# A change to a kernel

A Trainium2 kernel in Tile. Each change is traced through the code before it is run; then its result is given, and at the end why.

## The inputs

The reference program's inputs, by name, type and shape:

~~~text
x: float32 [4, 128, 96, 96]
L0_conv_in_proj_w: float32 [512, 32]
L0_conv_in_proj_b: float32 [512]
L0_conv_dw_w: float32 [256, 1, 5]
L0_conv_ssm_in_w: float32 [32, 256]
L0_conv_ssm_delta_w: float32 [32, 256]
L0_conv_ssm_delta_b: float32 [32]
L0_conv_ssm_b_w: float32 [32, 256]
L0_conv_ssm_b_b: float32 [32]
L0_conv_ssm_c_w: float32 [32, 256]
L0_conv_ssm_c_b: float32 [32]
L0_conv_ssm_d: float32 [32]
L0_conv_ssm_out_w: float32 [256, 32]
L0_conv_mix_w: float32 [256, 64]
L0_conv_mix_b: float32 [256]
L0_conv_out_proj_w: float32 [128, 256]
L0_conv_out_proj_b: float32 [128]
L0_conv_fuse_w: float32 [128, 512]
L0_conv_fuse_b: float32 [128]
~~~

## The kernel

This version passes the check below.

~~~python
from contextlib import ExitStack
import concourse.bass as bass
import concourse.tile as tile
from concourse import mybir
from concourse._compat import with_exitstack
from concourse.masks import make_identity
F32 = mybir.dt.float32
AF = mybir.ActivationFunctionType
ALU = mybir.AluOpType
P = 128
B, DIM, HH, WW = 4, 128, 96, 96
L = HH * WW
HID, MH, K = 256, 32, 5
GN_GROUPS, GN_EPS = 32, 1e-5
DMIN, DMAX = 0.999, 0.9999
PAD = K // 2
R = 4
LN = 16
NS = HH // LN
N = LN * WW // R
M = WW // R
LAG = 12
UB = 8
@with_exitstack
def conv_preact_kernel(
    ctx: ExitStack,
    tc: tile.TileContext,
    xr: bass.AP,
    xs: bass.AP,
    in_wT: bass.AP,
    in_b: bass.AP,
    dw_v: bass.AP,
    dw_c: bass.AP,
    proj_wT: bass.AP,
    proj_b: bass.AP,
    ssm_d: bass.AP,
    ssm_out_wT: bass.AP,
    mix_w: bass.AP,
    mix_b: bass.AP,
    out_w: bass.AP,
    out_b: bass.AP,
    fuse_wT: bass.AP,
    fuse_b: bass.AP,
    out: bass.AP,
):
    nc = tc.nc
    wp = ctx.enter_context(tc.tile_pool(name="weights", bufs=1))
    big = ctx.enter_context(tc.tile_pool(name="big", bufs=1))
    sp = ctx.enter_context(tc.tile_pool(name="stats", bufs=2))
    ps = ctx.enter_context(tc.tile_pool(name="psum", bufs=1, space=bass.MemoryType.PSUM))
    acc = big.tile([P, HH, R, M], F32, name="acc")
    accf = acc.rearrange("p h r m -> p (h r m)")
    x_in = [big.tile([P, R, N + 1], F32, name=f"x_in{s}") for s in range(2)]
    phases = [
        (b, order, dirs)
        for b in range(B)
        for order, dirs in (("V", ((0, 2), (1, 3))), ("H", ((2, 0), (3, 1))))
    ]
    units = []
    for ph, (b, order, dirs) in enumerate(phases):
        for st in range(NS):
            for p in range(R):
                for s in range(2):
                    units.append(
                        {
                            "b": b,
                            "order": order,
                            "lay": dirs[s][0],
                            "dir": dirs[s][1],
                            "st": st,
                            "step": ph * NS + st,
                            "p": p,
                            "s": s,
                            "k": 2 * p + s,
                            "id": f"{ph}_{st}_{p}_{s}",
                        }
                    )
    NU = len(units)
    def psx(name):
        return ps.tile([P, 512], F32, tag="x", bufs=5, name=name)
    gmean = wp.tile([P, P], F32, name="gmean")
    per = DIM // GN_GROUPS
    nc.gpsimd.memset(gmean, 1.0 / per)
    for base, step, mult in ((0, -per, 1), (per - 1, per, -1)):
        nc.gpsimd.affine_select(
            out=gmean,
            in_=gmean,
            compare_op=ALU.is_ge,
            fill=0.0,
            base=base,
            pattern=[[step, GN_GROUPS], [0, per]],
            channel_multiplier=mult,
        )
    gmask = wp.tile([P, 4], F32, name="gmask")
    nc.gpsimd.memset(gmask, 1.0)
    for base, step, mult in ((0, -MH, 1), (MH - 1, MH, -1)):
        nc.gpsimd.affine_select(
            out=gmask,
            in_=gmask,
            compare_op=ALU.is_ge,
            fill=0.0,
            base=base,
            pattern=[[step, 4]],
            channel_multiplier=mult,
        )
    eps = wp.tile([P, 1], F32, name="eps")
    nc.gpsimd.memset(eps, GN_EPS)
    SC = 384
    NSC = L // SC
    stats = {}
    def stats_of(b):
        if b not in stats:
            stats[b] = sp.tile([P, NSC, 6], F32, tag="bn", name=f"bn_{b}")
        return stats[b]
    def stats_finish(b):
        mv = sp.tile([P, 2], F32, tag="mv", name=f"mv_{b}")
        nc.vector.bn_aggr(mv, stats[b].rearrange("p c s -> p (c s)"))
        yield
        pm = psx(f"pm_{b}")
        nc.tensor.matmul(pm[:, 0:1], gmean, mv[:, 0:1], start=True, stop=True)
        norm = sp.tile([P, 2], F32, tag="norm", name=f"norm_{b}")
        nc.vector.tensor_copy(norm[:, 0:1], pm[:, 0:1])
        dev = sp.tile([P, 1], F32, tag="dev", name=f"dev_{b}")
        nc.vector.tensor_sub(dev, mv[:, 0:1], norm[:, 0:1])
        ex = sp.tile([P, 1], F32, tag="ex", name=f"ex_{b}")
        nc.vector.scalar_tensor_tensor(ex, dev, dev, mv[:, 1:2], ALU.mult, ALU.add)
        gm4 = sp.tile([P, 4], F32, tag="gm4", name=f"gm4_{b}")
        nc.vector.tensor_scalar_mul(gm4, gmask, norm[:, 0:1])
        yield
        pv = psx(f"pv_{b}")
        nc.tensor.matmul(pv[:, 0:1], gmean, ex, start=True, stop=True)
        std = sp.tile([P, 1], F32, tag="std", name=f"std_{b}")
        nc.scalar.activation(std, pv[:, 0:1], AF.Sqrt, bias=eps)
        nc.vector.reciprocal(norm[:, 1:2], std)
        wn = sp.tile([P, P], F32, tag="wn", name=f"wn_{b}")
        nc.vector.tensor_scalar_mul(wn, w_in, norm[:, 1:2])
        yield
        pb = psx(f"pbn_{b}")
        nc.tensor.matmul(pb[:, 0:4], wn, gm4, start=True, stop=True)
        bn = sp.tile([P, 4], F32, tag="bnorm", name=f"bnorm_{b}")
        nc.vector.tensor_sub(bn, b_in, pb[:, 0:4])
        nc.vector.tensor_scalar_mul(bn[:, 2:4], bn[:, 2:4], 0.5)
        bs = sp.tile([P, 2, 4], F32, tag="bsilu", name=f"bsilu_{b}")
        for q in range(R):
            for g in range(4):
                nc.gpsimd.tensor_copy(
                    bs[32 * q : 32 * q + 32, :, g], bn[32 * g : 32 * g + 32, 0:2]
                )
        stats[b] = (wn, bn, bs)
    b0 = phases[0][0]
    for c in range(NSC):
        part = accf[:, bass.ts(c, SC)]
        nc.sync.dma_start(part, xr[b0, :, bass.ts(c, SC)])
        nc.vector.bn_stats(stats_of(b0)[:, c, :], part)
    def load_front(step, s):
        if step * UB < NU:
            un = units[step * UB + s]
            nc.sync.dma_start(
                x_in[s][0:64, :, :],
                xs[un["b"], un["lay"], 0:64, :, bass.ds(un["st"] * N, N + 1)],
            )
    def gate_at(un):
        return (un["p"] + PAD) % R, (un["p"] + PAD) // R
    def load_gate(i):
        if i < NU:
            un = units[i]
            q, _ = gate_at(un)
            nc.sync.dma_start(
                x_in[un["s"]][64:P, q, :],
                xs[un["b"], un["lay"], 64:P, q, bass.ds(un["st"] * N, N + 1)],
            )
    for s in range(2):
        load_front(0, s)
    for i in range(UB):
        load_gate(i)
    def load(src, shape, name, pool=wp):
        t = pool.tile(shape, F32, tag=name, name=name)
        nc.scalar.dma_start(t, src)
        return t
    w_in = load(in_wT, [P, P], "w_in")
    b_in = load(in_b, [P, 4], "b_in")
    w_tap = load(dw_c, [P, K], "w_tap")
    w_proj = load(proj_wT, [P, 2, 4 * MH], "w_proj")
    b_proj = load(proj_b, [P, 2], "b_proj")
    d_sb = load(ssm_d, [P, 1], "d_sb")
    w_so = load(ssm_out_wT, [P, HID], "w_so")
    nc.vector.tensor_scalar_mul(b_proj[64:P, 0:1], b_proj[64:P, 0:1], 0.5)
    nc.vector.tensor_scalar_mul(
        w_proj[:, :, 2 * MH : 3 * MH], w_proj[:, :, 2 * MH : 3 * MH], 0.5
    )
    band = wp.tile([P, 2, R, 2, 4, 32], F32, name="band")
    w_fin = wp.tile([P, 4, 2, P], F32, name="w_fin")
    b_fin = wp.tile([P, 1], F32, name="b_fin")
    with tc.tile_pool(name="prep", bufs=1) as pp:
        w_dw = load(dw_v, [P, 2, 4, 8], "w_dw", pp)
        id32 = pp.tile([P, 32], F32, name="id32")
        ident = pp.tile([P, P], F32, name="ident")
        make_identity(nc, ident)
        for q in range(R):
            r = slice(32 * q, 32 * q + 32)
            nc.gpsimd.tensor_copy(id32[r, :], ident[r, r])
        for j in range(2):
            for p in range(R):
                for k in range(2):
                    for g in range(4):
                        m = R * k - p + R - 1
                        nc.gpsimd.tensor_scalar_mul(
                            band[:, j, p, k, g, :], id32, w_dw[:, j, g, m : m + 1]
                        )
        w_out = load(out_w, [P, HID], "w_out", pp)
        w_fuse = load(fuse_wT, [P, 4, P], "w_fuse", pp)
        b_mix = load(mix_b, [P, 2], "b_mix", pp)
        b_out = load(out_b, [P, 1], "b_out", pp)
        b_fuse = load(fuse_b, [P, 1], "b_fuse", pp)
        w_mix = pp.tile([P, 2, P], F32, name="w_mix")
        nc.gpsimd.memset(w_mix, 0.0)
        gm = HID // 4
        for g in range(4):
            r = (g % 2) * gm
            nc.scalar.dma_start(
                w_mix[r : r + gm, g // 2, r : r + gm], mix_w[g * gm : (g + 1) * gm, :]
            )
        w_of = pp.tile([P, 4, 2, P], F32, name="w_of")
        for d in range(4):
            for j in range(2):
                pt = psx(f"pof_{d}_{j}")
                nc.tensor.matmul(
                    pt[:, :P], w_out[:, bass.ts(j, P)], w_fuse[:, d, :], start=True, stop=True
                )
                nc.scalar.copy(w_of[:, d, j, :], pt[:, :P])
        for d in range(4):
            for j in range(2):
                pt = psx(f"pfin_{d}_{j}")
                nc.tensor.matmul(
                    pt[:, :P], w_mix[:, j, :], w_of[:, d, j, :], start=True, stop=True
                )
                nc.scalar.mul(w_fin[:, d, j, :], pt[:, :P], 0.5)
        pb = psx("pb")
        terms = [(w_of[:, d, j, :], b_mix[:, j : j + 1]) for d in range(4) for j in range(2)]
        terms += [(w_fuse[:, d, :], b_out) for d in range(4)]
        for i, (lhsT, rhs) in enumerate(terms):
            nc.tensor.matmul(
                pb[:, 0:1], lhsT, rhs, start=(i == 0), stop=(i == len(terms) - 1)
            )
        nc.vector.tensor_add(b_fin, pb[:, 0:1], b_fuse)
    wk = ctx.enter_context(tc.tile_pool(name="work", bufs=2))
    def stats_chunk(b, c):
        t = wk.tile([P, SC], F32, tag="xs", name=f"xs_{b}_{c}")
        nc.sync.dma_start(t, xr[b, :, bass.ts(c, SC)])
        nc.vector.bn_stats(stats_of(b)[:, c, :], t)
    def mm(o, col, lhsT, rhs, start, stop):
        r = slice(32 * col, 32 * col + 32)
        nc.tensor.matmul(o[r, : rhs.shape[-1]], lhsT, rhs, start=start, stop=stop,
                         skip_group_check=True)
    def by_taps(s, j):
        return s == 0 and j == 1
    sils = {}
    def rows(i, bi):
        front = gate = None
        if i is not None:
            step, k = divmod(i, UB)
            s, g = divmod(k, 4)
            un = units[step * UB + s]
            wn, bn, bsil = stats[un["b"]]
            if g == 0:
                sils[step, s] = wk.tile(
                    [P, 2, 4, N + 1], F32, tag=f"sil{s}", name=f"sil_{step}_{s}"
                )
            sil = sils[step, s]
            pf = [psx(f"pf_{i}_{j}") for j in range(2)]
            front = (un, wn, bsil, s, g, sil, pf)
        if bi is not None:
            bu = units[bi]
            gwn, gbn, _ = stats[bu["b"]]
            pg = [psx(f"pg_{bu['id']}_{j}") for j in range(2)]
            gate = (bu, gwn, gbn, pg)
        for c in range(4):
            if front:
                for j in range(2):
                    r = slice(32 * j, 32 * j + 32)
                    m, q = (c, g) if by_taps(s, j) else (g, c)
                    mm(pf[j], c, wn[r, 32 * m : 32 * m + 32], x_in[s][r, q, :], True, True)
            if gate:
                q, off = gate_at(bu)
                for j in range(2):
                    r = slice(64 + 32 * j, 96 + 32 * j)
                    mm(pg[j], c, gwn[r, 32 * c : 32 * c + 32],
                       x_in[bu["s"]][r, q, off : off + N], True, True)
        if gate:
            pz = ps.tile([P, 2, 512], F32, tag="z", name=f"pz_{bu['id']}")
            z = scans[bu["step"]][1]
            for c in range(4):
                for j in range(2):
                    r = slice(64 * j + 32 * bu["s"], 64 * j + 32 * bu["s"] + 32)
                    mm(pz[:, j, :], c, w_so[r, 128 * j + 32 * c : 128 * j + 32 * c + 32],
                       z[r, bu["p"], :], True, True)
        if gate:
            gv = wk.tile([P, 2, N], F32, tag="gv", name=f"gv_{bu['id']}")
            for j in range(2):
                nc.scalar.activation(
                    gv[:, j, :], pg[j][:, :N], AF.Tanh, bias=gbn[:, 2 + j : 3 + j], scale=0.5
                )
            load_gate(bi + UB)
            nc.vector.tensor_add(pz[:, :, :N], pz[:, :, :N], bu["u"])
            nc.vector.scalar_tensor_tensor(gv, gv, 1.0, pz[:, :, :N], ALU.add, ALU.mult)
            bu["v"] = gv
        if front:
            for j in range(2):
                nc.scalar.activation(
                    sil[:, j, g, :],
                    pf[j][:, : N + 1],
                    AF.Silu,
                    bias=bn[:, j : j + 1] if by_taps(s, j) else bsil[:, j, g : g + 1],
                )
            if g == 3:
                for j in range(2):
                    if un["st"] == 0:
                        r = (slice(0, P), slice(0, 2)) if by_taps(s, j) else (slice(0, 64), slice(0, 4))
                        nc.gpsimd.memset(sil[r[0], j, r[1], 0:1], 0.0)
                    if un["st"] == NS - 1:
                        r = (slice(0, P), slice(2, 4)) if by_taps(s, j) else (slice(64, P), slice(0, 4))
                        nc.gpsimd.memset(sil[r[0], j, r[1], N : N + 1], 0.0)
                load_front(step + 1, s)
    def conv(un, j):
        sil = sils[un["step"], un["s"]]
        pc = psx(f"pc_{un['id']}_{j}")
        for k in range(2):
            for g in range(4):
                mm(pc, g, band[:, j, un["p"], k, g, :], sil[:, j, g, k : k + N], k == 0, k == 1)
        nc.scalar.copy(un["u"][:, j, :], pc[:, :N])
    def new_u(un):
        un["u"] = wk.tile([P, 2, N], F32, tag="u", bufs=LAG + 1, name=f"u_{un['id']}")
    def taps(un, ks):
        sil, j = sils[un["step"], un["s"]], 1
        if 0 in ks:
            un["pt"] = psx(f"pt_{un['id']}")
        for k in ks:
            off, q = divmod(un["p"] + k, R)
            src, part = sil[:, j, q, off : off + N], un["pt"][:, :N]
            if k == 0:
                nc.scalar.activation(part, src, AF.Copy, scale=w_tap[:, 0:1])
            else:
                nc.vector.scalar_tensor_tensor(
                    un["u"][:, j, :] if k == K - 1 else part,
                    src,
                    w_tap[:, k : k + 1],
                    part,
                    ALU.mult,
                    ALU.add,
                )
    scans = {}
    qb, qc, qa, qs = (slice(MH * i, MH * (i + 1)) for i in range(4))
    def proj(i, which):
        un = units[i]
        step, p = un["step"], un["p"]
        if step not in scans:
            scans[step] = [
                wk.tile([P, N, R], F32, tag="t0", name=f"t0_{step}").rearrange("p n r -> p r n"),
                wk.tile([P, R, N], F32, tag="t1", name=f"t1_{step}"),
            ]
        ta, tb = scans[step]
        pp = ps.tile([P, 512], F32, tag="p", name=f"pp_{un['id']}_{which}")
        cols = (qb, qb, qa, qa) if which == 0 else (qc, qc, qs, qs)
        for j in range(2):
            for c in range(4):
                mm(pp, c, w_proj[:, j, cols[c]], units[i + c % 2]["u"][:, j, :], j == 0, j == 1)
        if which == 0:
            nc.scalar.activation(ta[:, p, :], pp[:, :N], AF.Tanh, bias=b_proj[:, 0:1])
            a = ta[64:P, p, :]
            half = (DMAX - DMIN) / 2
            nc.gpsimd.tensor_scalar(a, a, half, DMIN + half, ALU.mult, ALU.add)
            nc.gpsimd.tensor_scalar(a, a, 0.9999, 0.0001, ALU.min, ALU.max)
        else:
            nc.scalar.activation(
                tb[0:64, p, :], pp[0:64, :N], AF.Tanh, bias=b_proj[0:64, 1:2]
            )
            nc.scalar.activation(tb[64:P, p, :], pp[64:P, :N], AF.Copy, scale=d_sb[64:P, :])
            un["pp"] = pp
    def products(i):
        un = units[i]
        (ta, tb), p, pp = scans[un["step"]], un["p"], un["pp"]
        nc.vector.tensor_mul(ta[0:64, p, :], pp[64:P, :N], ta[0:64, p, :])
    def scan(step, part):
        ta = scans[step][0]
        seq = ta.rearrange("p r n -> p (n r)")
        r = bass.ts(part, R * N // 2)
        if part:
            init = ta[0:64, R - 1, N // 2 - 1 : N // 2]
        elif units[step * UB]["st"] == 0:
            init = 0.0
        else:
            init = scans[step - 1][0][0:64, R - 1, N - 1 : N]
        nc.vector.tensor_tensor_scan(
            seq[0:64, r], seq[64:P, r], seq[0:64, r], init, ALU.mult, ALU.add
        )
    def outputs(step, p):
        ta, tb = scans[step]
        nc.vector.tensor_mul(tb[0:64, p, :], tb[0:64, p, :], ta[0:64, p, :])
        nc.vector.tensor_add(tb[64:P, p, :], tb[0:64, p, :], tb[64:P, p, :])
        nc.gpsimd.tensor_copy(tb[0:64, p, :], tb[64:P, p, :])
    def accumulate(bu):
        b, s, p, st = bu["b"], bu["s"], bu["p"], bu["st"]
        py = psx(f"py_{bu['id']}")
        for j in range(2):
            for c in range(4):
                mm(py, c, w_fin[:, bu["dir"], j, 32 * c : 32 * c + 32], bu["v"][:, j, :],
                   j == 0, j == 1)
        y = py[:, :N]
        if s:
            y, p, st = y[:, ::-1], R - 1 - p, NS - 1 - st
        if bu["order"] == "V":
            part = acc.rearrange("p (m q) r c -> p m q r c", q=R)[
                :, :, p, :, bass.ds(st * LN // R, LN // R)
            ]
            y = y.rearrange("p (c r m) -> p m r c", r=R, m=M)
            nc.vector.tensor_add(part, y, part)
            return
        part = acc[:, bass.ts(st, LN), p, :]
        y = y.rearrange("p (h m) -> p h m", m=M)
        if s == 0:
            nc.vector.scalar_tensor_tensor(part, y, b_fin, part, ALU.add, ALU.add)
        else:
            nc.vector.tensor_add(part, y, part)
        if bu["st"] >= NS // 2 and bu["p"] == R - 1:
            r = bass.ts(st, LN * WW)
            nc.sync.dma_start(out[b, :, r], accf[:, r])
            if b + 1 < B:
                nc.sync.dma_start(accf[:, r], xr[b + 1, :, r])
    later = []
    def unit(t):
        bi, k = t - LAG, t % UB
        un = units[t] if t < NU else None
        if t % 2 and 0 <= t - 3 < NU:
            products(t - 3)
        if t % 2 and 0 <= t - 11 < NU:
            d = units[t - 11]
            outputs(d["step"], d["p"])
        if un and k % 2 == 0:
            taps(un, range(1, K))
        rows(t + UB if t + UB < NU else None, bi if 0 <= bi < NU else None)
        if un:
            conv(un, 0)
            if k % 2:
                conv(un, 1)
        if 0 <= bi - 1 < NU:
            accumulate(units[bi - 1])
        if later:
            next(later[0], None)
        if un and un["order"] == "V" and k % 2 == 0 and un["b"] + 1 < B:
            stats_chunk(un["b"] + 1, (un["st"] * UB + k) // 2)
            if un["st"] == NS - 1 and k == UB - 2:
                later[:] = [stats_finish(un["b"] + 1)]
        if k in (1, 2) and 0 <= t // UB - 1 < NU // UB:
            scan(t // UB - 1, k - 1)
        if k % 2 and un:
            proj(t - 1, 0)
        elif k % 2 == 0 and 2 <= t <= NU:
            proj(t - 2, 1)
        if t + 1 < NU:
            new_u(units[t + 1])
            if k % 2:
                taps(units[t + 1], [0])
    for _ in stats_finish(b0):
        pass
    for i in range(UB):
        rows(i, None)
    new_u(units[0])
    taps(units[0], [0])
    with tc.manual_schedule(
        engines={nc.tensor.engine, nc.vector.engine, nc.scalar.engine, nc.gpsimd.engine}
    ):
        for t in range(NU + LAG + 1):
            unit(t)
_NAMES = [
    "xr", "xs", "in_wT", "in_b", "dw_v", "dw_c", "proj_wT", "proj_b", "ssm_d", "ssm_out_wT",
    "mix_w", "mix_b", "out_w", "out_b", "fuse_wT", "fuse_b",
]
def kernel(**inputs):
    import numpy as np
    import concourse.bacc as bacc
    from concourse.bass_utils import run_bass_kernel_spmd
    v = {k.removeprefix("L0_conv_"): np.asarray(a) for k, a in inputs.items()}
    x = v["x"]
    def halves(wT):
        return wT.reshape(2, P, -1).transpose(1, 0, 2)
    seq_h = x.reshape(B, DIM, L)
    seq_v = x.transpose(0, 1, 3, 2).reshape(B, DIM, L)
    seqs = np.stack([seq_v, seq_v[:, :, ::-1], seq_h, seq_h[:, :, ::-1]], axis=1)
    seqs = np.pad(seqs, ((0, 0), (0, 0), (0, 0), (PAD, PAD)))
    dw = np.pad(v["dw_w"].reshape(2, 4, 32, K), ((0, 0), (0, 0), (0, 0), (R - 1, R)))
    bb, cb, db = v["ssm_b_b"], v["ssm_c_b"], v["ssm_delta_b"]
    laid = {
        "xr": x.reshape(B, DIM, HH, M, R).transpose(0, 1, 2, 4, 3).reshape(B, DIM, L),
        "xs": seqs.reshape(B, 4, DIM, L // R + 1, R).transpose(0, 1, 2, 4, 3),
        "in_wT": v["in_proj_w"].reshape(4, P, 32).transpose(0, 2, 1).reshape(P, P),
        "in_b": v["in_proj_b"].reshape(4, P).T,
        "dw_v": np.stack([dw[..., q : q + 8] for q in range(R)])
        .transpose(0, 3, 1, 2, 4)
        .reshape(P, 2, 4, 8),
        "dw_c": v["dw_w"].reshape(HID, K)[P:],
        "proj_wT": halves(
            np.concatenate(
                [v["ssm_b_w"], v["ssm_c_w"], v["ssm_delta_w"], v["ssm_in_w"]], axis=0
            ).T
        ),
        "proj_b": np.stack(
            [np.concatenate([bb, bb, db, db]), np.concatenate([cb, cb, cb, cb])], axis=1
        ),
        "ssm_d": np.tile(v["ssm_d"], 4).reshape(P, 1),
        "ssm_out_wT": np.tile(v["ssm_out_w"].T, (4, 1)),
        "mix_w": v["mix_w"],
        "mix_b": v["mix_b"].reshape(2, P).T,
        "out_w": v["out_proj_w"],
        "out_b": v["out_proj_b"].reshape(P, 1),
        "fuse_wT": v["fuse_w"].reshape(DIM, 4, DIM).transpose(2, 1, 0),
        "fuse_b": v["fuse_b"].reshape(P, 1),
    }
    nc = bacc.Bacc("TRN2", target_bir_lowering=False, num_devices=1)
    arrays, args = {}, []
    for name in _NAMES:
        a = np.ascontiguousarray(laid[name])
        arrays[f"in_{name}"] = a
        args.append(
            nc.dram_tensor(
                f"in_{name}", a.shape, mybir.dt.from_np(a.dtype), kind="ExternalInput"
            ).ap()
        )
    res = nc.dram_tensor("out_0", (B, DIM, L), F32, kind="ExternalOutput").ap()
    with tile.TileContext(nc) as tc:
        conv_preact_kernel(tc, *args, res)
    r = run_bass_kernel_spmd(nc, [arrays], core_ids=[0])
    y = r.results[0]["out_0"].reshape(B, DIM, HH, R, M)
    return np.ascontiguousarray(y.transpose(0, 1, 2, 4, 3)).reshape(B, DIM, HH, WW)
~~~

## The check

Each version is built for the chip and then run in the instruction-level simulator with its race detector on. The run must end, and the outputs must be finite and agree with the reference within bounds. A version can fail by a data race, a semaphore race, a deadlock, NaN or inf, wrong values, a read of memory that it has not written, or a refusal by the build. The simulator fills memory that was never written with NaN and refuses most reads of bytes that still belong to an earlier tile. Tile gives a tile its slot at its first write; tiles of one tag take their slots in the order in which the code first writes them, while other ready work may be reordered; a deadlock over slots is found when the kernel is built.

## Change 1, to the kernel above

~~~diff
--- before.py
+++ after.py
@@ -19,7 +19,7 @@
 NS = HH // LN
 N = LN * WW // R
 M = WW // R
-LAG = 12
+LAG = 6
 UB = 8
 @with_exitstack
 def conv_preact_kernel(
@@ -76,8 +76,11 @@
                         }
                     )
     NU = len(units)
-    def psx(name):
-        return ps.tile([P, 512], F32, tag="x", bufs=5, name=name)
+    psum = ps.tile([P, 8, 512], F32, name="psum")
+    GATE, FRONT, CONV_R, Y_F, SMALL = (0, 1), (2, 3), (0, 1), 2, 3
+    SSM, PROJ, Y_R, CONV_F = (4, 6), (5, 4), 6, 7
+    def bank(i):
+        return psum[:, i, :]
     gmean = wp.tile([P, P], F32, name="gmean")
     per = DIM // GN_GROUPS
     nc.gpsimd.memset(gmean, 1.0 / per)
@@ -116,7 +119,7 @@
         mv = sp.tile([P, 2], F32, tag="mv", name=f"mv_{b}")
         nc.vector.bn_aggr(mv, stats[b].rearrange("p c s -> p (c s)"))
         yield
-        pm = psx(f"pm_{b}")
+        pm = bank(SMALL)
         nc.tensor.matmul(pm[:, 0:1], gmean, mv[:, 0:1], start=True, stop=True)
         norm = sp.tile([P, 2], F32, tag="norm", name=f"norm_{b}")
         nc.vector.tensor_copy(norm[:, 0:1], pm[:, 0:1])
@@ -127,7 +130,7 @@
         gm4 = sp.tile([P, 4], F32, tag="gm4", name=f"gm4_{b}")
         nc.vector.tensor_scalar_mul(gm4, gmask, norm[:, 0:1])
         yield
-        pv = psx(f"pv_{b}")
+        pv = bank(SMALL)
         nc.tensor.matmul(pv[:, 0:1], gmean, ex, start=True, stop=True)
         std = sp.tile([P, 1], F32, tag="std", name=f"std_{b}")
         nc.scalar.activation(std, pv[:, 0:1], AF.Sqrt, bias=eps)
@@ -135,7 +138,7 @@
         wn = sp.tile([P, P], F32, tag="wn", name=f"wn_{b}")
         nc.vector.tensor_scalar_mul(wn, w_in, norm[:, 1:2])
         yield
-        pb = psx(f"pbn_{b}")
+        pb = bank(SMALL)
         nc.tensor.matmul(pb[:, 0:4], wn, gm4, start=True, stop=True)
         bn = sp.tile([P, 4], F32, tag="bnorm", name=f"bnorm_{b}")
         nc.vector.tensor_sub(bn, b_in, pb[:, 0:4])
@@ -223,19 +226,19 @@
         w_of = pp.tile([P, 4, 2, P], F32, name="w_of")
         for d in range(4):
             for j in range(2):
-                pt = psx(f"pof_{d}_{j}")
+                pt = bank(2 * (d % 4) + j)
                 nc.tensor.matmul(
                     pt[:, :P], w_out[:, bass.ts(j, P)], w_fuse[:, d, :], start=True, stop=True
                 )
                 nc.scalar.copy(w_of[:, d, j, :], pt[:, :P])
         for d in range(4):
             for j in range(2):
-                pt = psx(f"pfin_{d}_{j}")
+                pt = bank(2 * (d % 4) + j)
                 nc.tensor.matmul(
                     pt[:, :P], w_mix[:, j, :], w_of[:, d, j, :], start=True, stop=True
                 )
                 nc.scalar.mul(w_fin[:, d, j, :], pt[:, :P], 0.5)
-        pb = psx("pb")
+        pb = bank(0)
         terms = [(w_of[:, d, j, :], b_mix[:, j : j + 1]) for d in range(4) for j in range(2)]
         terms += [(w_fuse[:, d, :], b_out) for d in range(4)]
         for i, (lhsT, rhs) in enumerate(terms):
@@ -255,8 +258,7 @@
     def by_taps(s, j):
         return s == 0 and j == 1
     sils = {}
-    def rows(i, bi):
-        front = gate = None
+    def rows(i, bi, front_banks=FRONT):
         if i is not None:
             step, k = divmod(i, UB)
             s, g = divmod(k, 4)
@@ -267,86 +269,83 @@
                     [P, 2, 4, N + 1], F32, tag=f"sil{s}", name=f"sil_{step}_{s}"
                 )
             sil = sils[step, s]
-            pf = [psx(f"pf_{i}_{j}") for j in range(2)]
-            front = (un, wn, bsil, s, g, sil, pf)
         if bi is not None:
             bu = units[bi]
             gwn, gbn, _ = stats[bu["b"]]
-            pg = [psx(f"pg_{bu['id']}_{j}") for j in range(2)]
-            gate = (bu, gwn, gbn, pg)
+            gq, off = gate_at(bu)
         for c in range(4):
-            if front:
-                for j in range(2):
+            for j in range(2):
+                if i is not None:
                     r = slice(32 * j, 32 * j + 32)
                     m, q = (c, g) if by_taps(s, j) else (g, c)
-                    mm(pf[j], c, wn[r, 32 * m : 32 * m + 32], x_in[s][r, q, :], True, True)
-            if gate:
-                q, off = gate_at(bu)
-                for j in range(2):
+                    mm(bank(front_banks[j]), c, wn[r, 32 * m : 32 * m + 32], x_in[s][r, q, :],
+                       True, True)
+                if bi is not None:
                     r = slice(64 + 32 * j, 96 + 32 * j)
-                    mm(pg[j], c, gwn[r, 32 * c : 32 * c + 32],
-                       x_in[bu["s"]][r, q, off : off + N], True, True)
-        if gate:
-            pz = ps.tile([P, 2, 512], F32, tag="z", name=f"pz_{bu['id']}")
-            z = scans[bu["step"]][1]
-            for c in range(4):
-                for j in range(2):
-                    r = slice(64 * j + 32 * bu["s"], 64 * j + 32 * bu["s"] + 32)
-                    mm(pz[:, j, :], c, w_so[r, 128 * j + 32 * c : 128 * j + 32 * c + 32],
-                       z[r, bu["p"], :], True, True)
-        if gate:
+                    mm(bank(GATE[j]), c, gwn[r, 32 * c : 32 * c + 32],
+                       x_in[bu["s"]][r, gq, off : off + N], True, True)
+        if bi is not None:
             gv = wk.tile([P, 2, N], F32, tag="gv", name=f"gv_{bu['id']}")
             for j in range(2):
                 nc.scalar.activation(
-                    gv[:, j, :], pg[j][:, :N], AF.Tanh, bias=gbn[:, 2 + j : 3 + j], scale=0.5
+                    gv[:, j, :],
+                    bank(GATE[j])[:, :N],
+                    AF.Tanh,
+                    bias=gbn[:, 2 + j : 3 + j],
+                    scale=0.5,
                 )
             load_gate(bi + UB)
-            nc.vector.tensor_add(pz[:, :, :N], pz[:, :, :N], bu["u"])
-            nc.vector.scalar_tensor_tensor(gv, gv, 1.0, pz[:, :, :N], ALU.add, ALU.mult)
             bu["v"] = gv
-        if front:
+        if i is not None:
             for j in range(2):
                 nc.scalar.activation(
                     sil[:, j, g, :],
-                    pf[j][:, : N + 1],
+                    bank(front_banks[j])[:, : N + 1],
                     AF.Silu,
                     bias=bn[:, j : j + 1] if by_taps(s, j) else bsil[:, j, g : g + 1],
                 )
             if g == 3:
                 for j in range(2):
+                    tap = by_taps(s, j)
                     if un["st"] == 0:
-                        r = (slice(0, P), slice(0, 2)) if by_taps(s, j) else (slice(0, 64), slice(0, 4))
-                        nc.gpsimd.memset(sil[r[0], j, r[1], 0:1], 0.0)
+                        r, q = (slice(0, P), slice(0, 2)) if tap else (slice(0, 64), slice(0, 4))
+                        nc.gpsimd.memset(sil[r, j, q, 0:1], 0.0)
                     if un["st"] == NS - 1:
-                        r = (slice(0, P), slice(2, 4)) if by_taps(s, j) else (slice(64, P), slice(0, 4))
-                        nc.gpsimd.memset(sil[r[0], j, r[1], N : N + 1], 0.0)
+                        r, q = (slice(0, P), slice(2, 4)) if tap else (slice(64, P), slice(0, 4))
+                        nc.gpsimd.memset(sil[r, j, q, N : N + 1], 0.0)
                 load_front(step + 1, s)
+    def ssm_out(bi):
+        pair = units[bi], units[bi + 1]
+        z, p = scans[pair[0]["step"]][1], pair[0]["p"]
+        for c in range(4):
+            for s in range(2):
+                for j in range(2):
+                    r = slice(64 * j + 32 * s, 64 * j + 32 * s + 32)
+                    mm(bank(SSM[s] + j), c, w_so[r, 128 * j + 32 * c : 128 * j + 32 * c + 32],
+                       z[r, p, :], True, True)
+        for s, bu in enumerate(pair):
+            pz, gv = psum[:, SSM[s] : SSM[s] + 2, :N], bu["v"]
+            nc.vector.tensor_add(pz, pz, bu["u"])
+            nc.vector.scalar_tensor_tensor(gv, gv, 1.0, pz, ALU.add, ALU.mult)
     def conv(un, j):
         sil = sils[un["step"], un["s"]]
-        pc = psx(f"pc_{un['id']}_{j}")
+        pc = bank(CONV_R[j] if un["s"] else CONV_F)
         for k in range(2):
             for g in range(4):
                 mm(pc, g, band[:, j, un["p"], k, g, :], sil[:, j, g, k : k + N], k == 0, k == 1)
         nc.scalar.copy(un["u"][:, j, :], pc[:, :N])
     def new_u(un):
-        un["u"] = wk.tile([P, 2, N], F32, tag="u", bufs=LAG + 1, name=f"u_{un['id']}")
+        un["u"] = wk.tile([P, 2, N], F32, tag="u", bufs=2 * LAG + 2, name=f"u_{un['id']}")
     def taps(un, ks):
         sil, j = sils[un["step"], un["s"]], 1
-        if 0 in ks:
-            un["pt"] = psx(f"pt_{un['id']}")
         for k in ks:
             off, q = divmod(un["p"] + k, R)
-            src, part = sil[:, j, q, off : off + N], un["pt"][:, :N]
+            src, part = sil[:, j, q, off : off + N], un["u"][:, j, :]
             if k == 0:
                 nc.scalar.activation(part, src, AF.Copy, scale=w_tap[:, 0:1])
             else:
                 nc.vector.scalar_tensor_tensor(
-                    un["u"][:, j, :] if k == K - 1 else part,
-                    src,
-                    w_tap[:, k : k + 1],
-                    part,
-                    ALU.mult,
-                    ALU.add,
+                    part, src, w_tap[:, k : k + 1], part, ALU.mult, ALU.add
                 )
     scans = {}
     qb, qc, qa, qs = (slice(MH * i, MH * (i + 1)) for i in range(4))
@@ -359,27 +358,25 @@
                 wk.tile([P, R, N], F32, tag="t1", name=f"t1_{step}"),
             ]
         ta, tb = scans[step]
-        pp = ps.tile([P, 512], F32, tag="p", name=f"pp_{un['id']}_{which}")
+        pp = bank(PROJ[which])
         cols = (qb, qb, qa, qa) if which == 0 else (qc, qc, qs, qs)
         for j in range(2):
             for c in range(4):
                 mm(pp, c, w_proj[:, j, cols[c]], units[i + c % 2]["u"][:, j, :], j == 0, j == 1)
-        if which == 0:
-            nc.scalar.activation(ta[:, p, :], pp[:, :N], AF.Tanh, bias=b_proj[:, 0:1])
-            a = ta[64:P, p, :]
-            half = (DMAX - DMIN) / 2
-            nc.gpsimd.tensor_scalar(a, a, half, DMIN + half, ALU.mult, ALU.add)
-            nc.gpsimd.tensor_scalar(a, a, 0.9999, 0.0001, ALU.min, ALU.max)
-        else:
+        if which == 1:
             nc.scalar.activation(
                 tb[0:64, p, :], pp[0:64, :N], AF.Tanh, bias=b_proj[0:64, 1:2]
             )
             nc.scalar.activation(tb[64:P, p, :], pp[64:P, :N], AF.Copy, scale=d_sb[64:P, :])
-            un["pp"] = pp
-    def products(i):
+    def inputs(i):
         un = units[i]
-        (ta, tb), p, pp = scans[un["step"]], un["p"], un["pp"]
-        nc.vector.tensor_mul(ta[0:64, p, :], pp[64:P, :N], ta[0:64, p, :])
+        ta, p = scans[un["step"]][0], un["p"]
+        nc.scalar.activation(ta[:, p, :], bank(PROJ[0])[:, :N], AF.Tanh, bias=b_proj[:, 0:1])
+        a = ta[64:P, p, :]
+        half = (DMAX - DMIN) / 2
+        nc.gpsimd.tensor_scalar(a, a, half, DMIN + half, ALU.mult, ALU.add)
+        nc.gpsimd.tensor_scalar(a, a, 0.9999, 0.0001, ALU.min, ALU.max)
+        nc.vector.tensor_mul(ta[0:64, p, :], bank(PROJ[1])[64:P, :N], ta[0:64, p, :])
     def scan(step, part):
         ta = scans[step][0]
         seq = ta.rearrange("p r n -> p (n r)")
@@ -395,12 +392,12 @@
         )
     def outputs(step, p):
         ta, tb = scans[step]
-        nc.vector.tensor_mul(tb[0:64, p, :], tb[0:64, p, :], ta[0:64, p, :])
-        nc.vector.tensor_add(tb[64:P, p, :], tb[0:64, p, :], tb[64:P, p, :])
+        nc.gpsimd.tensor_mul(ta[64:P, p, :], tb[0:64, p, :], ta[0:64, p, :])
+        nc.gpsimd.tensor_add(tb[64:P, p, :], ta[64:P, p, :], tb[64:P, p, :])
         nc.gpsimd.tensor_copy(tb[0:64, p, :], tb[64:P, p, :])
     def accumulate(bu):
         b, s, p, st = bu["b"], bu["s"], bu["p"], bu["st"]
-        py = psx(f"py_{bu['id']}")
+        py = bank(Y_R if s else Y_F)
         for j in range(2):
             for c in range(4):
                 mm(py, c, w_fin[:, bu["dir"], j, 32 * c : 32 * c + 32], bu["v"][:, j, :],
@@ -427,50 +424,58 @@
             if b + 1 < B:
                 nc.sync.dma_start(accf[:, r], xr[b + 1, :, r])
     later = []
-    def unit(t):
-        bi, k = t - LAG, t % UB
-        un = units[t] if t < NU else None
-        if t % 2 and 0 <= t - 3 < NU:
-            products(t - 3)
-        if t % 2 and 0 <= t - 11 < NU:
-            d = units[t - 11]
+    def pair(t):
+        i, k, bi = 2 * t, t % R, 2 * (t - LAG)
+        conv_here = i < NU
+        front = i + UB if i + UB < NU else None
+        back = 0 <= bi < NU
+        if 0 <= i - 2 < NU:
+            inputs(i - 2)
+        rows(front, bi if back else None)
+        if 0 <= bi - 2 < NU:
+            accumulate(units[bi - 1])
+        if conv_here:
+            conv(units[i], 0)
+        if k < 2 and 0 <= t // R - 1 < NU // UB:
+            scan(t // R - 1, k)
+        if 0 <= i - 10 < NU:
+            d = units[i - 10]
             outputs(d["step"], d["p"])
-        if un and k % 2 == 0:
-            taps(un, range(1, K))
-        rows(t + UB if t + UB < NU else None, bi if 0 <= bi < NU else None)
-        if un:
-            conv(un, 0)
-            if k % 2:
-                conv(un, 1)
-        if 0 <= bi - 1 < NU:
-            accumulate(units[bi - 1])
+        if conv_here:
+            un = units[i]
+            if un["order"] == "V" and un["b"] + 1 < B:
+                stats_chunk(un["b"] + 1, un["st"] * R + k)
+                if un["st"] == NS - 1 and k == R - 1:
+                    later[:] = [stats_finish(un["b"] + 1)]
+        if front is not None or back:
+            rows(None if front is None else front + 1, bi + 1 if back else None)
+        if back:
+            ssm_out(bi)
+        if conv_here:
+            new_u(units[i + 1])
+            for j in range(2):
+                conv(units[i + 1], j)
+        if back:
+            accumulate(units[bi])
         if later:
             next(later[0], None)
-        if un and un["order"] == "V" and k % 2 == 0 and un["b"] + 1 < B:
-            stats_chunk(un["b"] + 1, (un["st"] * UB + k) // 2)
-            if un["st"] == NS - 1 and k == UB - 2:
-                later[:] = [stats_finish(un["b"] + 1)]
-        if k in (1, 2) and 0 <= t // UB - 1 < NU // UB:
-            scan(t // UB - 1, k - 1)
-        if k % 2 and un:
-            proj(t - 1, 0)
-        elif k % 2 == 0 and 2 <= t <= NU:
-            proj(t - 2, 1)
-        if t + 1 < NU:
-            new_u(units[t + 1])
-            if k % 2:
-                taps(units[t + 1], [0])
+        if i + 2 < NU:
+            new_u(units[i + 2])
+            taps(units[i + 2], range(K))
+        if conv_here:
+            proj(i, 1)
+            proj(i, 0)
     for _ in stats_finish(b0):
         pass
     for i in range(UB):
-        rows(i, None)
+        rows(i, None, (2 * (i % 2), 2 * (i % 2) + 1))
     new_u(units[0])
-    taps(units[0], [0])
+    taps(units[0], range(K))
     with tc.manual_schedule(
         engines={nc.tensor.engine, nc.vector.engine, nc.scalar.engine, nc.gpsimd.engine}
     ):
-        for t in range(NU + LAG + 1):
-            unit(t)
+        for t in range(NU // 2 + LAG + 1):
+            pair(t)
 _NAMES = [
     "xr", "xs", "in_wT", "in_b", "dw_v", "dw_c", "proj_wT", "proj_b", "ssm_d", "ssm_out_wT",
     "mix_w", "mix_b", "out_w", "out_b", "fuse_wT", "fuse_b",
~~~

### Trace

1. Hunks in order.
- `LAG` 12 → 6, now counted in pairs.
- `psx` (tag `x`) is replaced by one PSUM tile `psum` [128, 8, 512] fp32 with fixed banks: GATE 0,1; FRONT 2,3; CONV_R 0,1; Y_F 2; SMALL 3; SSM 4-5 and 6-7; PROJ 5,4; Y_R 6; CONV_F 7.
- `stats_finish` uses bank 3; prep uses banks `2*d+j`, `pb` bank 0.
- `rows`: front and gate matmuls interleaved per `j`; the SSM part leaves.
- New `ssm_out`: both units of a pair, banks 4..7.
- `conv`: fixed banks. `new_u`: tag `u` bufs 13 → 14.
- `taps` accumulates in `u[:, 1, :]` in SBUF.
- `proj`: which 0 only multiplies; new `inputs` reads banks 5 and 4.
- `outputs`: VectorE → GpSimd, product goes to `ta[64:P, p, :]`.
- `accumulate`: bank 6 or 2.
- `unit` → `pair`, 192+7 trips; prologue `rows` alternates banks (0,1),(2,3).

2. PSUM size: 8 × 512 × 4 = 16384 bytes a partition, exactly the eight banks. Tags `x`, `z` and `p` are all gone, so nothing else is in the pool. SBUF gains one `u` slot, 2 × 384 × 4 = 3072 bytes. Large items: `acc` 36864, `x_in` 12320, `band` 8192, `sil` 4 × 12320, `u` 14 × 3072, `t0`/`t1` 4 × 6144, `gv` 6144, `xs` 3072, about 183 KB plus about 9 KB of weights and stats; this stays more than 5 KiB under about 208 KiB.

3. Bank contents in program order within `pair(t)`: `inputs(i-2)` reads 5 and 4, written by the two `proj` calls that ended `pair(t-1)`, with no write between. `rows` writes and reads 0-3; `accumulate(bi-1)` 6; `conv(i,0)` 7; second `rows` 0-3; `ssm_out` 4-7; `conv(i+1)` 0,1; `accumulate(bi)` 2; stats 3; `proj` 4 then 5. Every reader precedes the next writer of its bank, and each `stats_finish` segment consumes bank 3 before its `yield`.

4. Do two row tiles write one bank with only queue order between them? The Trainium skill, "PSUM — Partial Sum Buffer", warns that different row tiles may not write one bank at once. In `rows` the row tiles 0, 32, 64, 96 go to banks 2, 3, 0, 1; in `ssm_out` r = 0, 64, 32, 96 go to 4, 5, 6, 7. Across calls a bank's next matmul waits on the previous reader, which waited on the previous matmul: bank 4 goes `ssm_out` → `scalar_tensor_tensor` → `proj`. Accumulation groups (`k == 0`, `j == 0`) open one per quadrant `c`, so no `start` clears another group's bits.

5. Two engines reading one bank: in `inputs`, VectorE reads `bank(PROJ[1])[64:P]`, which ScalarE reads in `proj(…, 1)`. The `tensor_mul` needs `ta[0:64]` from the ScalarE Tanh issued after those reads, so it follows them by data.

6. Slots. `u`: before `ssm_out(2t-12)` units up to 2t exist, 13 live; `new_u(2t+1)` is the 14th, and its slot's old owner 2t-13 was last read in `ssm_out` of pair t-1. `gv` (bufs 2): first `rows` allocates `gv[bi]`, old owner bi-2 finished in pair t-1; second allocates `gv[bi+1]`, old owner bi-1 finished by `accumulate(units[bi-1])` just before. `sil0` of step S+1 is allocated at pair 4S; step S-1 was last read by `conv` at 4S-1. `t0`/`t1` of step S+2 come at the end of pair 4S+8: `outputs(S,3)` runs earlier in that pair and `scan(S+1,0)` too, but `ssm_out` reads `tb` of step S, p=2 and 3, at pairs 4S+8 and 4S+9. For p=3: unit 8S+6, t = 4S+3+6 = 4S+9, later than `proj(i,1)` at the end of pair 4S+8.

7. Follow that. Step 0, p=3: bi = 6, t = 9. At t = 8, `proj(16, 1)` allocates `t1_2` and writes it at once: `activation(tb[0:64, p, :], …)` on ScalarE. With bufs 2 it needs the slot of `t1_0`, released only after `ssm_out(6)` at t = 9 on TensorE. How did the passing code fare? `proj(t-1,0)` for unit 16 at t=17 wrote `t0` only; `t1_2` was first written by `proj(16,1)` at t=18, while gate units 6 and 7 read `z` at t=18 and t=19. At t=19 `rows` issues gate and front matmuls, then the `pz` matmuls of unit 7, whose inputs must not need ScalarE work behind the blocked write. There `pz` for unit 7 needed the `z` slot (VectorE) and the five-deep `x` rotation, whose slots earlier ScalarE work had freed, so TensorE could reach the release.

8. In the new code, what stands on TensorE ahead of `ssm_out(6)` at t=9, under `manual_schedule` order? First `rows(26, 6)` writes banks 0-3, last read at t=8 before `proj`; these go. `accumulate(units[5])` goes. `conv(units[18], 0)` writes bank 7, free. The second `rows(27, 7)` writes banks 0-3 again and must wait for the ScalarE Tanh and Silu of the first `rows` at t=9. Those stand on ScalarE behind the `tb` activation of t=8. The Trainium skill, "PSUM — Partial Sum Buffer", states that the ScalarE queue is strict FIFO and that matmuls start in program order.

9. The cycle: ScalarE `activation(tb…)` of `proj(16,1)` waits for the `t1_0` slot; the slot waits for `ssm_out(6)` matmuls reading `z[r, 3, :]`; those follow the second `rows` matmuls; those wait for ScalarE reads of banks 0-3 queued after the blocked activation. `ssm_out(6)` also writes bank 4, which the blocked activation itself must read first, since `PROJ[1]` = 4 = `SSM[0]`. That is a direct two-instruction cycle, independent of any queue order. `wk` has `bufs=2` and `t1` passes no other `bufs`.

10. Index check of step 6: `bi = 2*(t-LAG)` = 6 gives t = 9; units are ordered p then s, so unit 6 is p=3, step 0; unit 16 is step 2, i = 16 at t = 8. `scans[step]` keeps the old tile for `ssm_out`. The overlap holds for every step.

11. Remaining places. `outputs(S,p)` at pair 4S+5+p follows `scan(S,1)` at 4S+5, so overwriting `ta[64:P]` is safe; `scan(S,0)` at 4S+4 follows `inputs` for p=3 in that pair. The GpSimd `tensor_mul` reads partitions 0:64 and writes 64:128, all SBUF; whether the builder accepts it, the Trainium skill does not say. `accumulate(units[bi-1])` covers odd units up to 383 at t=198. `taps(units[i+2])` at pair 4S+3 reads `sil0` of step S+1, filled by pair 4S+1.

12. Weighing: the `t1` slot cycle at t=8/9 is certain on every schedule, because of the write-after-read on bank 4, and a deadlock over slots is found at build. The only rival met earlier is a possible refusal of the partition-shifting GpSimd multiply. The forecast is a deadlock.

Verdict before the run: it deadlocks (chance of passing: 5 in 100).

### Result

The version deadlocked.

~~~text
DeadlockException: Deadlock detected!
Tile xs_1_11_1691 (needed by I-1692, InstDMACopy from kernel.py::252) is waiting for a slot of tag 'xs' of pool 'work' (bufs=2); all of that tag's slots are held by xs_1_10_1547, xs_1_9_1401.
Tile t1_2_1334 (needed by I-1343, InstActivation from kernel.py::367) is waiting for a slot of tag 't1' of pool 'work' (bufs=2); all of that tag's slots are held by t1_0_498, t1_1_821.
If the tiles on a line above must be live at the same time, raise bufs= for their tag or give some of them another tag.
  line 534, in kernel: with tile.TileContext(nc) as tc:
~~~

## Trying a fix

Steps 7 to 9 found this fault: `t1_2_1334`, needed by I-1343 at line 367, waits with `bufs=2` on `t1_0_498`. The repair must put `ssm_out(6)` before `proj(16, 1)`; `LAG = 5` does so without more SBUF. The `xs_1_11_1691` line is likely a consequence.

~~~diff
--- before.py
+++ after.py
@@ -20,5 +20,5 @@
 N = LN * WW // R
 M = WW // R
-LAG = 6
+LAG = 5
 UB = 8
 @with_exitstack
~~~

`ssm_out(6)` moves to pair 8, after `outputs(0, 3)` and before `proj(16, 1)`, so both the slot and bank 4 are released by earlier work. Tag `u` drops to 12 slots: `new_u(2t+1)` reuses unit 2t-11, finished in pair t-1, and `new_u(2t+2)` reuses 2t-10, finished just before. The tail of 198 pairs still reaches the last `accumulate`. The remaining risk is a hidden refusal or race, such as the GpSimd multiply across partitions. Chance of passing: 86 in 100.

The patched version passed the check.

The run confirms that `LAG = 5` cures the fault for the check; the patched version was not run on a chip. The patch orders the last `z` read ahead of the slot's reuse. It gives up one pair of the change's lag and, through `bufs=2 * LAG + 2`, two `u` slots. The other place to mend is the `t1` line, with a third slot, so the repair did not have to put `ssm_out(6)` before `proj(16, 1)`. That the `xs` line is a consequence is borne out: `xs` was left as it was.

## Why change 1 failed

The deciding rule is the check's: a tile takes its slot at its first write, so tiles that must be live together need as many slots. Before the change the first write of `t1_2` also came ahead of the last `z` read, but that read's matmuls went to `pz`, which the waiting activation never read. The change made the two share a bank, and so closed the circle.

On a chip. The build stops while the instructions are being ordered, so no program exists and nothing reaches a chip.

The trace in hindsight. Step 6 found the overlap, and step 9 closed the cycle through the shared bank; both hold. Step 6 is loose where it places `t0` with `t1` at the end of pair 4S+8: both `tile()` calls stand there, but `t0` is first written, and so takes its slot, in `inputs` of pair 4S+9; this does not touch the `t1` cycle. The trace did not foresee the `xs` line. The doubt of step 11 is settled for the check only: the patched version keeps the GpSimd `tensor_mul` into `ta[64:P, p, :]`, and it builds and matches; it was not run on a chip. Step 8 rested on `manual_schedule` keeping program order, and step 7 did not run the five-slot `x` rotation by hand; the direct two-instruction cycle of step 9 needs neither, while the longer one told before it there does need the queue order.

To carry over. When a change regroups a software pipeline or alters its lag, find for every pool tag the trip of tile n's last use and the trip of the first write of tile n + `bufs`. If the write comes first, check whether that last user depends on the blocked writer, for example through a shared PSUM bank or through the order of an engine's queue.
